# A change to a kernel

A Trainium2 kernel in raw Bass. Each change is traced through the code before it is run; then its result is given, and at the end why.

## The inputs

From the reference program:

~~~python
kernel_name = 'mk_gnn_preln_d4_gnn_r8_d6eeb2'
~~~

The reference program's inputs, by name, type and shape:

~~~text
x: float32 [1250, 512]
src: int32 [21250]
dst: int32 [21250]
edge_attr_128: float32 [21250, 128]
edge_weight: float32 [21250]
edge_weight1: float32 [21250, 1]
L0_gnn_W_self: float32 [512, 512]
L0_gnn_W_neigh: float32 [512, 512]
L0_gnn_bias: float32 [512]
L0_gnn_gamma: float32 [512]
L0_gnn_beta: float32 [512]
L1_gnn_W1: float32 [512, 256]
L1_gnn_b1: float32 [256]
L1_gnn_W2: float32 [256, 512]
L1_gnn_b2: float32 [512]
L2_gnn_W1: float32 [512, 640]
L2_gnn_b1: float32 [512]
L2_gnn_W2: float32 [512, 512]
L2_gnn_b2: float32 [512]
L2_gnn_W_ih: float32 [1536, 512]
L2_gnn_W_hh: float32 [1536, 512]
L2_gnn_b_ih: float32 [1536]
L2_gnn_b_hh: float32 [1536]
L2_gnn_gamma: float32 [512]
L2_gnn_beta: float32 [512]
L2_gnn_run_mean: float32 [512]
L2_gnn_run_var: float32 [512]
L3_gnn_W: float32 [512, 512]
L3_gnn_b: float32 [512]
~~~

## The kernel

This version passes the check below. Parts that the changes do not touch are left out, as marked.

~~~python
from contextlib import ExitStack
import numpy as np
import concourse.bass as bass
from concourse import mybir
F32 = mybir.dt.float32
I32 = mybir.dt.int32
F32R = mybir.dt.float32r
BF16 = mybir.dt.bfloat16
ALU = mybir.AluOpType
ACT = mybir.ActivationFunctionType
AX_X = mybir.AxisListType.X
P = 128
N = 1250
E = 21250
# ... lines 15 to 17 left out
NT = -(-N // P)
KT = D // P
LAST = N - (NT - 1) * P
JV = E // P
REST = E - JV * P
COL = 8
J = -(-(JV + 1) // COL) * COL
PAIR = 2 * P
CELLS = NT * NT
CELL_CHUNKS = (E + CELLS * (P - 1)) // P
CELL_CHUNKS = -(-CELL_CHUNKS // 8) * 8
DST_PAIRS = -(-((E + NT * (PAIR - 1)) // PAIR) // 4) * 4
DST_CHUNKS = 2 * DST_PAIRS
AW = CELLS * P
SPARE = 2
# ... lines 33 to 42 left out
def build_gnn(nc, x_in, src_in, dst_in, attr_in, w_in, w1_in, w_self, w_neigh, b0, gamma0, beta0,
              w1_1, b1_1, w2_1, b2_1, w1_2, b1_2, w2_2, b2_2, w_ih, w_hh, b_ih, b_hh,
              gamma2, beta2, mean2, var2, w_3, b_3, out):
    cell_rows = nc.dram_tensor("cell_rows", (P * (CELL_CHUNKS + SPARE), 4), F32, kind="Internal").ap()
    dst_rows = nc.dram_tensor("dst_rows", (P * (DST_CHUNKS + SPARE), EW), F32, kind="Internal").ap()
    p_rows = nc.dram_tensor("p_rows", (NT * P, D), F32, kind="Internal").ap()
    stored_blocks = ["w1h", "hh0", "hh1", "hh2", "w3"]
# ... lines 50 to 53 left out
    ys_dram = nc.dram_tensor("ys", (P, NT * D), F32, kind="Internal").ap()
    adj3_dram = nc.dram_tensor("adj3", (P, AW), F32, kind="Internal").ap()
    w1e_dram = nc.dram_tensor("wt_w1e", (P, D), F32, kind="Internal").ap()
    with ExitStack() as ctx:
        def sb(name, shape, dt=F32):
            return ctx.enter_context(nc.sbuf_tensor(name, shape, dt))
        def sem(name):
            return ctx.enter_context(nc.semaphore(name))
# ... lines 62 to 71 left out
        adj = arena[:, 0:2 * AW]
# ... lines 73 to 82 left out
        cellm = free[:, 0:CELL_CHUNKS * 4].rearrange("p (c w) -> p c w", c=CELL_CHUNKS)
        pay1 = sb("pay1", [P, J, 4])
        idx1 = sb("idx1", [P, J], I32)
        idx2 = sb("idx2", [P, J], I32)
        pay2 = sb("pay2", [P, J, 2])
# ... lines 88 to 99 left out
        tabf = sb("tabf", [P, 4])
        places_at = sb("places_at", [1, CELL_CHUNKS + DST_PAIRS], I32)
        cell_at = places_at[:, 0:CELL_CHUNKS]
        dst_at = places_at[:, CELL_CHUNKS:]
        gidx = sb("gidx", [P, GROUP], I32)
        pb = [ctx.enter_context(nc.psum_tensor(f"pb{n}", [P, 512], F32)) for n in range(8)]
        adj3 = adj.rearrange("p (m c d) -> p m c d", m=2, c=CELLS)
# ... lines 107 to 119 stand in the diff
            a = xf[:, cursor[0]:cursor[0] + words]
            cursor[0] += words
            return a if dt is F32 else a.bitcast(dt)
# ... lines 123 to 139 stand in the diff
        endp = temp(B1)
        offs = temp(B1)
        pidx = temp(3)
        cmp_t = temp(B1)
        assert cursor[0] <= NT * D
        assert GROUP * P + GROUP // 2 * 3 * P <= arena.shape[1] - 3 * AW
        spare = arena[:, 3 * AW:]
# ... lines 147 to 155 left out
        b2_wide = hf[:, 2 * KT * D:2 * KT * D + D].rearrange("p (k f) -> p k f", k=KT)
        c_out = hf[:, 2 * KT * D + D:2 * KT * D + 2 * D]
        b2_col = vec[:, 0, 0:KT]
        early = adj[:, 0:6 * D].rearrange("p (b f) -> p b f", b=6)
# ... lines 160 to 170 left out
        gru_w = adj[:, low.shape[1]:low.shape[1] + 6 * KT * D].rearrange("p (b k f) -> p b k f", b=6, k=KT)
        gru_end = low.shape[1] + 6 * KT * D
        acur = [gru_end]
        def adj_part(words):
            a = adj[:, acur[0]:acur[0] + words]
            acur[0] += words
# ... lines 177 to 179 left out
        erow_i = erow.bitcast(I32)
# ... lines 181 to 189 left out
        assert acur[0] <= 2 * CELLS * P
        at3 = gru_end + 6 * D
        assert at3 >= parts3.shape[1] and at3 + 2 * NT * P <= vec2_start
        adj_part3 = adj[:, at3:at3 + 2 * NT * P].rearrange("p (b s d) -> p b s d", b=2, s=NT)
        b1_v, bx_v, by_v, bz_v, bw_v, cr_v, cz_v, cn_v = (vec2[:, k] for k in range(8))
# ... lines 195 to 207 stand in the diff
        sorted_all = sem("sorted_all")
        vec_folded = sem("vec_folded")
        x1_ready = sem("x1_ready")
        square_ready, root_ready = sem("square_ready"), sem("root_ready")
        sums_clear = sem("sums_clear")
        for_act, act_read = sem("for_act"), sem("act_read")
        for_dve, dve_read = sem("for_dve"), sem("dve_read")
        pool_passed = sem("pool_passed")
        c_scattered = [sem(f"c_scattered{k}") for k in range(COL)]
# ... lines 217 to 219 left out
        e_scattered = [sem(f"e_scattered{k}") for k in range(COL)]
# ... lines 221 to 228 left out
        b2_loaded, b2_ready = sem("b2_loaded"), sem("b2_ready")
# ... lines 230 to 251 left out
        w1e_loaded = sem("w1e_loaded")
        vec2_loaded = sem("vec2_loaded")
        gate_in, gate_out = sem("gate_in"), sem("gate_out")
        x_done = sem("x_done")
# ... lines 256 to 262 stand in the diff
            act_jobs += [("w", n, k) for k in range(5 if n == 0 else KT)]
            if name[0:2] == "ih":
                act_jobs += [("m", third, k) for k in range(KT)] + [("c", third)]
        for t in range(NT + 1):
# ... lines 267 to 269 left out
        for t in range(NT):
            h1_jobs += ([("h1T", t + 1)] if t + 1 < NT else []) + [("g1", t)]
        act_jobs += h1_jobs + [("a1T", t) for t in range(NT)]
        act_jobs += [("h2T", t) for t in range(NT)]
# ... lines 274 to 280 stand in the diff
                order += ([(a, t + 2)] if t + 2 < NT else []) + [(y, t)]
            return order
        dve_jobs += [("y0", t) for t in range(NT)]
        dve_jobs += [("x1", t) for t in range(NT)] + sums_then("a1", "y1")
        dve_jobs += [("p2", t) for t in range(NT)]
        for t in range(NT):
            dve_jobs += [("r", t), ("z", t), ("hn", t), ("in", t)]
        dve_jobs += sums_then("agg3", "y3")
        V = numbered(dve_jobs)
# ... lines 290 to 298 left out
        def act_bank(job):
            return pb[A[job] % 4]
        def dve_bank(job):
            return pb[4 + V[job] % 4]
# ... lines 303 to 305 left out
        def store_weights(sp, n):
            sp.wait_ge(act_read, wj[n])
            if n == 0:
                sp.dma_start(w1e_dram, tiles[:, 0]).then_inc(wt_stored[0], 16)
# ... lines 310 to 328 stand in the diff
            for k in range(6):
                sp.dma_start(dz[:, k * part:(k + 1) * part], h.rearrange("p t d -> p (t d)")[:, 0:part]).then_inc(zeroed, 16)
            for n, (name, third) in enumerate(blocks):
                if n >= 2:
                    sp.wait_ge(for_act, wj[n - 2])
                wide = DE + D if name == "w1h" else D
                raw = raw_src[name]
# ... lines 336 to 342 stand in the diff
                if blocks[n - 2][0][0:2] == "ih":
                    gate = blocks[n - 2][1]
                    sp.wait_ge(act_read, A[("c", gate)] + 1)
                    sp.dma_start(wt_dram[f"m{gate}"], m_out.rearrange("p k f -> p (k f)")).then_inc(m_stored, 16)
                    sp.dma_start(c_dram[gate], c_out).then_inc(m_stored, 16)
            sp.wait_ge(b2_ready, 1)
            for k, v in enumerate((b0, gamma0, beta0)):
                sp.dma_start(vec[:, k], v.rearrange("(a f) -> a f", a=1).to_broadcast([P, D])).then_inc(vec_loaded, 16)
# ... lines 351 to 355 left out
            for t in range(1, NT + 2):
# ... lines 357 to 359 left out
                if t >= 2:
                    sp.wait_ge(dve_read, V[("ys", t - 2)] + 1)
                    sp.dma_start(ys_dram[:, (t - 2) * D:(t - 1) * D], ye[:, t % 2]).then_inc(ye_stored[t % 2], 16)
            sp.wait_ge(for_dve, V[("ys", NT - 1)] + 1)
# ... lines 364 to 366 left out
            for k in range(COL):
                sp.wait_ge(c_scattered[k], 16 * (J // COL))
            sp.dma_start(free[:, 0:CELL_CHUNKS * 4],
                         cell_rows.rearrange("(p c) w -> p (c w)", p=P)[:, 0:CELL_CHUNKS * 4]).then_inc(cells_loaded, 16)
# ... lines 371 to 373 left out
            sp.wait_ge(block_added, CELL_CHUNKS)
# ... lines 375 to 390 left out
            def edge_turn(i, last):
                for q in range(2):
                    for k in range(4 * q, 4 * q + 4):
                        sp.wait_ge(e_scattered[k], 16 * i)
                    if not last or q == 0:
                        sp.dma_start(ering[:, 4 * q:4 * q + 4, 0:DE],
                                     edge_v[:, bass.ds(COL * i + 4 * q, 4), :]).then_inc(e_loaded[q], 16)
                    else:
                        k = JV - COL * i
                        sp.dma_start(ering[:, 4:k, 0:DE], edge_v[:, COL * i + 4:JV, :]).then_inc(e_loaded[q], 16)
                        sp.dma_start(ering[0:REST, k, 0:DE], attr_in[JV * P:E, :]).then_inc(e_loaded[q], 16)
# ... lines 402 to 411 left out
            sp.wait_ge(for_dve, V[("a1", NT - 1)] + 1)
            sp.dma_start(b1_v, b1_2.rearrange("(a f) -> a f", a=1).to_broadcast([P, D])).then_inc(b1_loaded, 16)
            for v, row in ((bx_v, b_ih[0:D]), (by_v, b_ih[D:2 * D]), (bz_v, b_ih[2 * D:3 * D]),
                           (bw_v, b_hh[2 * D:3 * D]), (sc_v, gamma2), (sh_v, beta2)):
                sp.dma_start(v, row.rearrange("(a f) -> a f", a=1).to_broadcast([P, D])).then_inc(vec2_loaded, 16)
# ... lines 417 to 420 left out
            sp.dma_start(vec[:, 0], b_hh[0:D].rearrange("(a f) -> a f", a=1).to_broadcast([P, D])).then_inc(vec2_loaded, 16)
            sp.dma_start(vec[:, 1], b_hh[D:2 * D].rearrange("(a f) -> a f", a=1).to_broadcast([P, D])).then_inc(vec2_loaded, 16)
# ... lines 423 to 429 left out
            for t in range(NT):
# ... lines 431 to 434 left out
                sp.wait_ge(dve_read, V[("p2", t)] + 1)
# ... lines 436 to 444 left out
            sp.dma_start(vec[:, 0], mean2.rearrange("(a f) -> a f", a=1).to_broadcast([P, D])).then_inc(vec2_loaded, 16)
            sp.dma_start(vec[:, 1], var2.rearrange("(a f) -> a f", a=1).to_broadcast([P, D])).then_inc(vec2_loaded, 16)
            sp.dma_start(vec[:, 2], b_3.rearrange("(a f) -> a f", a=1).to_broadcast([P, D])).then_inc(vec_loaded, 16)
# ... lines 448 to 463 left out
        def _(pool):
            def passed():
                pool.sem_inc(pool_passed, 1)
            nc.gpsimd.memset(srci, 0)
# ... lines 468 to 474 stand in the diff
            nc.gpsimd.affine_select(out=ident[:], in_=ident[:], compare_op=ALU.is_equal, fill=0.0, base=0,
                                    pattern=[[1, P]], channel_multiplier=-1).then_inc(const_ready, 1)
            nc.gpsimd.affine_select(out=tri, in_=tri, compare_op=ALU.is_gt, fill=0.0, base=0,
# ... lines 478 to 501 stand in the diff
                for q in range(TURN // 2):
                    pool.wait_ge(dst_hot, TURN // 2 * i + q + 1)
                    passed()
                    hot = ohd(2 * q, 2)
                    nc.gpsimd.tensor_tensor(hot[:, :, 1:3], hot[:, :, 0:1].to_broadcast([P, 2, 2, P]),
                                            cellm[:, bass.ds(TURN * i + 2 * q, 2), 2:4].unsqueeze(3).to_broadcast([P, 2, 2, P]),
                                            ALU.mult).then_inc(weighted, 1)
            weights_turn(0)
# ... lines 510 to 515 stand in the diff
                c = COL * i + 4 * q
                for k in range(4 * q, 4 * q + 4):
                    at_least(pool, e_scattered[k], 16 * i)
                passed()
                nc.gpsimd.tensor_copy(ering[:, 4 * q:4 * q + 4, DE:DE + 2], pay2[:, c:c + 4, :]).then_inc(e_ready, 1)
                pool.wait_ge(e_loaded[q], 16 * i + (32 if i == turns - 1 and q else 16))
                passed()
# ... lines 523 to 533 left out
            def gather_turn(i):
                for q in range(4):
                    at_least(pool, summed, GROUP * i + 2 * q - 6)
                    pool.wait_ge(erow_landed[q // 2], 16 * i + 16)
                    passed()
                    nc.gpsimd.tensor_copy(gidx[:, 2 * q:2 * q + 2], erow_i[:, 2 * q:2 * q + 2, DE]).then_inc(g_ready, 1)
                    pool.wait_ge(g_ready, 4 * i + q + 1)
                    passed()
# ... lines 542 to 546 left out
                gather_turn(i)
        @block.scalar
        def _(act):
            def copy_job(job, dst, src=None):
# ... lines 551 to 556 stand in the diff
                    act.wait_ge(wt_stored[m % 2], 16 * (m // 2 + 1) + (16 if m % 2 == 0 else 0))
                elif m >= 0:
                    act.wait_ge(for_act, A[("c", blocks[m][1])] + 1)
                for k in range(KT):
# ... lines 561 to 572 left out
            def one_hot_sources():
                def turn(i):
                    for q in range(TURN // 2):
                        at_least(act, block_done, TURN * i + 2 * q - 6)
                        for k in (2 * q, 2 * q + 1):
                            ins = nc.scalar.activation(ohs[:, k], iota1[:], ACT.Abs,
                                                       bias=cellm[:, bass.ds(TURN * i + k, 1), 0:1].rearrange("p a w -> p (a w)"))
                        ins.then_inc(src_distance, 1)
# ... lines 581 to 586 left out
            def root(job, ap):
                act.wait_ge(square_ready, ROOT[job] + 1)
# ... lines 589 to 592 left out
            for t in range(NT):
                if t >= 2:
                    act.wait_ge(for_dve, V[("ys", t - 2)] + 1)
# ... lines 596 to 609 left out
            for t in range(NT):
# ... lines 611 to 620 left out
                if t == 2 * KT - 1:
                    act.wait_ge(for_dve, V[("y0", NT - 1)] + 1)
# ... lines 623 to 644 left out
            def turned1(t):
                if t >= 2:
                    act.wait_ge(for_dve, V[("y1", t - 2)] + 1)
# ... lines 648 to 655 left out
            act.wait_ge(for_dve, V[("a1", NT - 1)] + 1)
            for t in range(NT):
                if t >= 2:
                    act.wait_ge(for_dve, V[("p2", t - 2)] + 1)
# ... lines 660 to 664 left out
            def turned_copy(c, k):
                act.wait_ge(turned, c + 1)
                at_least(act, edge_mm, c - 3)
                nc.scalar.copy(erowT[:, k % 4], pb[k % 2][:, 0:P]).then_inc(turned_read, 1)
# ... lines 669 to 695 left out
            def copies(t):
                if t >= 2:
                    act.wait_ge(for_dve, V[("in", t - 2)] + 1)
                copy_job(("r2T", t), r2T[t % 2])
                copy_job(("hgT", t), hgT[t % 2])
            def high_matrix(t):
                act.wait_ge(adj3_loaded[t % 2], 16 * (t // 2 + 1))
                if t >= 2:
                    act.wait_ge(for_dve, V[("agg3", t - 2)] + 1)
                nc.scalar.copy(a3[:, t % 2, 0], adj_part3[:, t % 2]).then_inc(high3, 1)
            def high_rows(k):
                act.wait_ge(h_ready, 2 * NT + k + 1)
                nc.scalar.copy(h3[:, 0, k], h[:, k]).then_inc(high3, 1)
            copies(0)
            for t in range(NT):
# ... lines 711 to 715 left out
                if t == NT - 1:
                    act.wait_ge(for_dve, V[("in", t)] + 1)
# ... lines 718 to 728 left out
            def turned3(t):
                if t >= 2:
                    act.wait_ge(for_dve, V[("y3", t - 2)] + 1)
# ... lines 732 to 738 left out
        def _(pe):
# ... lines 740 to 742 left out
            def to_dve(job):
                at_least(pe, dve_read, V[job] - 3)
                return dve_bank(job)
            def turn_tile(job, tile):
                b = to_act(job)
                k = tile.shape[-1] // P
                for q in range(k):
                    ins = nc.tensor.transpose(b[:, q * P:(q + 1) * P], tile[:, q * P:(q + 1) * P], ident[:])
                ins.then_inc(for_act, 1)
            def sort_products(job, cols):
                b = to_dve(job)
                nc.tensor.matmul(b[:, 0:cols], tri, ptot[:, 0:cols], start=True, stop=True)
                nc.tensor.matmul(b[:, 128:128 + cols], onesq, ptot[:, 0:cols], start=True, stop=True).then_inc(for_dve, 1)
            def linear(job, parts, wide):
                b, done = (to_dve(job), for_dve) if job in V else (to_act(job), for_act)
                n = sum(x.shape[1] for x, _ in parts)
                m = 0
                for x, w in parts:
                    for k in range(x.shape[1]):
                        ins = nc.tensor.matmul(b[:, 0:wide], x[:, k], w[:, k], start=m == 0, stop=m == n - 1)
                        m += 1
                ins.then_inc(done, 1)
            def turn_weights(n):
                pe.wait_ge(raw_loaded[n % 2], 16 * (n // 2 + 1))
                for k in range(5 if n == 0 else KT):
                    b = to_act(("w", n, k))
                    f = (k * P) % 640
# ... lines 770 to 782 stand in the diff
                    pe.wait_ge(w2_loaded, 16)
                    pe.wait_ge(b2_ready, 1)
                    pe.wait_ge(act_read, wj[n])
                    for k in range(KT + 1):
                        job = ("m", gate, k) if k < KT else ("c", gate)
                        b = to_act(job)
                        for o in range(KT):
                            left = w2_raw[:, o, k * P:(k + 1) * P] if k < KT else b2_wide[:, o]
                            ins = nc.tensor.matmul(b[:], left, ws[:, n % 2, o], start=o == 0, stop=o == KT - 1)
                        ins.then_inc(for_act, 1)
            pe.wait_ge(sorted_all, 1)
            b = to_dve("tables")
            nc.tensor.matmul(b[0:1, 0:P], tabf[:, 0:1], ident[:], start=True, stop=True)
            nc.tensor.matmul(b[0:1, P:2 * P], tabf[:, 1:2], ident[:], start=True, stop=True)
            nc.tensor.matmul(b[0:1, 2 * P:3 * P], tabf[:, 2:3], ident[:], start=True, stop=True)
            nc.tensor.matmul(b[0:1, 3 * P:4 * P], tabf[:, 3:4], ident[:], start=True, stop=True).then_inc(for_dve, 1)
# ... lines 799 to 822 left out
            def sum_neighbours(job, blocks_of, rows_of, wide):
                b = to_dve(job)
                for s in range(NT):
                    ins = nc.tensor.matmul(b[:, 0:wide], blocks_of[:, s], rows_of[:, s, 0:wide],
                                           start=s == 0, stop=s == NT - 1)
                ins.then_inc(for_dve, 1)
            def sum0(t, tiles_of):
                b = to_dve(("y0", t))
                for s in tiles_of:
                    ins = nc.tensor.matmul(b[:], matrix(0, t)[:, s], ws[:, s // KT, s % KT] if s < 2 * KT else h[:, s],
                                           start=s == 0, stop=s == NT - 1)
                if tiles_of[-1] == NT - 1:
                    ins.then_inc(for_dve, 1)
            def degrees(m):
                pe.wait_ge(deg_ready, m + 1)
                b = to_act(f"deg{m}")
                for t in range(NT):
                    ins = nc.tensor.matmul(b[:, t:t + 1], deg_parts[:, m, t], ones[:], start=True, stop=True)
                ins.then_inc(for_act, 1)
            pe.wait_ge(block_added, CELL_CHUNKS)
# ... lines 843 to 870 left out
            def turn1(t):
                pe.wait_ge(dve_read, V[("a1", t)] + 1)
# ... lines 873 to 891 left out
            pe.wait_ge(dve_read, V[("p2", NT - 1)] + 1)
# ... lines 893 to 947 left out
            def sum_neighbours3(t):
                b = to_dve(("agg3", t))
                pe.wait_ge(low3, A_LOW3[t])
                for k in range(NT):
                    if t == 0:
                        pe.wait_ge(low3, k + 2)
                    for left, right in ((0, 0), (0, 1), (1, 0)):
                        ins = nc.tensor.matmul(b[:], a3[:, t % 2, left, k], h3[:, right, k], start=k == 0 and left + right == 0,
                                               stop=k == NT - 1 and left == 1)
                ins.then_inc(for_dve, 1)
            def turn3(t):
                pe.wait_ge(dve_read, V[("agg3", t)] + 1)
# ... lines 960 to 971 left out
        def _(dve):
            chain = [0]
            def link(ins):
                chain[0] += 1
# ... lines 976 to 999 stand in the diff
                ohb, csb = oh[:, 0:buckets], cs[:, 0:buckets]
                link(vtt(ohb, iob[:, 0:buckets].unsqueeze(2).to_broadcast([P, buckets, J]),
                         bucket_of.unsqueeze(1).to_broadcast([P, buckets, J]), ALU.is_equal))
                flat_oh = ohb.rearrange("p b j -> p (b j)")
                flat_cs = csb.rearrange("p b j -> p (b j)")
                link(nc.vector.tensor_tensor_scan(flat_cs, flat_oh, flat_oh, 0.0, ALU.add, ALU.max))
                link(nc.vector.tensor_copy(pcum[:, 0:buckets], csb[:, :, J - 1]))
                nc.vector.tensor_copy(ptot[:, 0:1], pcum[:, 0:1])
                vtt(ptot[:, 1:buckets], pcum[:, 1:buckets], pcum[:, 0:buckets - 1],
                    ALU.subtract).then_inc(totals_ready, 1)
                b = dve_bank(job)
                dve.wait_ge(for_dve, V[job] + 1)
                link(vts(cnts[:, 0:buckets], b[:, 128:128 + buckets], float(unit - 1), None, ALU.add))
                link(nc.vector.tensor_copy(cnti[:, 0:buckets], cnts[:, 0:buckets]))
                link(vts(cnti[:, 0:buckets], cnti[:, 0:buckets], unit.bit_length() - 1, None, ALU.arith_shift_right))
                link(nc.vector.tensor_copy(nsup[:, 0:buckets], cnti[:, 0:buckets]))
                link(nc.vector.tensor_tensor_scan(endp[:, 0:buckets], nsup[:, 0:buckets], nsup[:, 0:buckets], 0.0,
                                                  ALU.add, ALU.max))
                link(vtt(offs[:, 0:buckets], endp[:, 0:buckets], nsup[:, 0:buckets], ALU.subtract))
                link(vts(offs[:, 0:buckets], offs[:, 0:buckets], float(unit), None, ALU.mult))
                link(nc.vector.memset(offs[:, buckets - 1:buckets], float(chunks * P)))
                link(vtt(offs[:, 0:buckets], offs[:, 0:buckets], b[:, 0:buckets], ALU.add))
                link(vtt(offs[:, 0:buckets], offs[:, 0:buckets], pcum[:, 0:buckets], ALU.subtract))
                link(vtt(offs[:, 0:buckets], offs[:, 0:buckets], ptot[:, 0:buckets], ALU.add))
                ins = vts(offs[:, 0:buckets], offs[:, 0:buckets], -1.0, None, ALU.add)
                ins.then_inc(dve_read, 1)
                dve.wait_ge(dve_read, V[job] + 1)
                for lo in range(0, J, width):
                    c = slice(lo, lo + width)
                    part = sel[:, 0:buckets * width].rearrange("p (b j) -> p b j", b=buckets)
                    for q in range(buckets):
                        ins = vstt(part[:, q], csb[:, q, c], offs[:, q:q + 1], ohb[:, q, c], ALU.add, ALU.mult)
                    link(ins)
                    link(nc.vector.tensor_reduce(sum_a[:, c], part.rearrange("p b j -> p j b"), AX_X, ALU.add))
                    link(nc.vector.tensor_copy(t_i[:, c], sum_a[:, c]))
                    link(vts(t_j[:, c], t_i[:, c], 7, None, ALU.arith_shift_right))
                    link(vts(t_i[:, c], t_i[:, c], P - 1, None, ALU.bitwise_and))
                    link(nc.vector.tensor_copy(sum_a[:, c], t_i[:, c]))
                    link(nc.vector.tensor_copy(sum_b[:, c], t_j[:, c]))
                    link(vstt(sum_a[:, c], sum_a[:, c], float(chunks + SPARE), sum_b[:, c], ALU.mult, ALU.add))
                    nc.vector.tensor_copy(idx[:, c], sum_a[:, c]).then_inc(ready, 1)
# ... lines 1041 to 1048 stand in the diff
            nc.vector.memset(adj[:, 6 * D:], 0.0)
            b = dve_bank("tables")
            dve.wait_ge(for_dve, V["tables"] + 1)
            link(nc.vector.tensor_copy(cell_at, b[0:1, 0:CELL_CHUNKS]))
            nc.vector.tensor_copy(dst_at, b[0:1, 3 * P:3 * P + DST_PAIRS]).then_inc(dve_read, 1)
            dve.wait_ge(dve_read, V["tables"] + 1)
            def inverse_root(job, ap, square):
                square.then_inc(square_ready, 1)
                dve.wait_ge(root_ready, ROOT[job] + 1)
                link(nc.vector.reciprocal(ap, ap))
            def layernorm(job, dst, src):
                link(nc.vector.bn_stats(stats[:], src))
                link(nc.vector.bn_aggr(one_mv[:], stats[:]))
                inverse_root(job, one_rstd[:], vts(one_rstd[:], one_mv[:, 1:2], LN_EPS, None, ALU.add))
                link(vts(dst, src, one_mv[:, 0:1], one_rstd[:], ALU.subtract, ALU.mult))
            def read(job, emit):
                dve.wait_ge(for_dve, V[job] + 1)
                emit(dve_bank(job)).then_inc(dve_read, 1)
                dve.wait_ge(dve_read, V[job] + 1)
            dve.wait_ge(vec_loaded, 48)
            def norm0(t):
# ... lines 1070 to 1074 left out
                vts(he[:, t % 4], he[:, t % 4], 0.0, None, ALU.max).then_inc(he_ready, 1)
# ... lines 1076 to 1091 left out
            def hots(i, q):
                at_least(dve, block_done, TURN * i + 2 * q - 6)
                vtt(ohd(2 * q, 2)[:, :, 0], iota1[:].unsqueeze(1).to_broadcast([P, 2, P]),
                    cellm[:, bass.ds(TURN * i + 2 * q, 2), 1:2].to_broadcast([P, 2, P]), ALU.is_equal).then_inc(dst_hot, 1)
# ... lines 1096 to 1100 left out
            def add_block(i, k, at):
# ... lines 1102 to 1105 left out
                vtt(cell, pb[k % 4][:, 0:3 * P].rearrange("p (m d) -> p m d", m=3), cell, ALU.add).then_inc(block_added, 1)
# ... lines 1107 to 1122 left out
            dve.wait_ge(block_added, CELL_CHUNKS)
# ... lines 1124 to 1126 left out
            for t in range(NT):
                ins = degree(0, t)
            ins.then_inc(deg_ready, 1)
# ... lines 1130 to 1138 left out
            for t in range(NT):
# ... lines 1140 to 1149 left out
                vstt(xs[:, t], y, one_rstd[:], xs[:, t], ALU.mult, ALU.add).then_inc(step, 1)
                dve.wait_ge(step, chain[0])
                dve.sem_inc(y_used, 1)
# ... lines 1153 to 1155 left out
                vts(mv[:, t, 0:1], mv[:, t, 0:1], rstd[:, t:t + 1], -1.0, ALU.mult, ALU.mult).then_inc(norm_ready, 1)
                if t < 4:
                    ins = degree(1, 6 + t)
                    if t == 3:
                        ins.then_inc(deg_ready, 1)
# ... lines 1161 to 1167 left out
            for t in range(NT):
# ... lines 1169 to 1171 left out
                vts(x, x, 0.0, dinv[:, t:t + 1], ALU.max, ALU.mult).then_inc(x1_ready, 1)
# ... lines 1173 to 1179 left out
            for t in range(NT):
# ... lines 1181 to 1188 left out
                vts(h[:, t], h[:, t], 0.0, None, ALU.max).then_inc(h_ready, 1)
# ... lines 1190 to 1196 left out
            vtt(by_v, by_v, vec[:, 1], ALU.add).then_inc(vec_folded, 1)
            dve.wait_ge(sums_clear, 1)
            def message(i, k):
                dve.wait_ge(edge_mm, GROUP * i + k + 1)
                dve.wait_ge(g_landed[k], 16 * i + 16)
                vtt(rows[:, k], e_bank(k)[:], rows[:, k], ALU.add).then_inc(msg_added, 1)
            def low(i, k):
                dve.wait_ge(high_ready, GROUP * i + k + 1)
                vstt(low_part[:, k % 4], rows[:, k], 0.0, high[:, k % 4].bitcast(F32), ALU.max, ALU.subtract).then_inc(msg_ready, 1)
            def add_sums(i, q):
# ... lines 1207 to 1211 left out
                vtt(tile, pb[4 + q % 2][:], tile, ALU.add).then_inc(sums_added, 1)
# ... lines 1213 to 1235 left out
            def low_matrix(t):
                dve.wait_ge(high3, A_LOW3[t])
                vtt(a3[:, t % 2, 1], adj_part3[:, t % 2], a3[:, t % 2, 0].bitcast(F32), ALU.subtract).then_inc(low3, 1)
            def low_rows(k):
                dve.wait_ge(high3, k + 2)
                vtt(h3[:, 1, k], h[:, k], h3[:, 0, k].bitcast(F32), ALU.subtract).then_inc(low3, 1)
            for t in range(NT):
                r, z, n, m = (gates[:, k] for k in range(4))
                count = deg[:, t:t + 1]
                for gate, name, c_v, b_v in ((r, "r", cr_v, bx_v), (z, "z", cz_v, by_v)):
                    read((name, t), lambda b: vstt(gate, c_v, count, b[:], ALU.mult, ALU.add))
                    vtt(gate, gate, b_v, ALU.add).then_inc(gate_in, 1)
# ... lines 1248 to 1260 left out
                vtt(n, n, m, ALU.add).then_inc(gate_in, 1)
# ... lines 1262 to 1270 left out
                vts(h[:, t], h[:, t], 0.0, None, ALU.max).then_inc(h_ready, 1)
# ... lines 1272 to 1282 left out
            for t in range(NT):
# ... lines 1284 to 1288 left out
                vtt(xs[:, t], xs[:, t], vec[:, 2], ALU.add).then_inc(x_done, 1)
# ... lines 1290 to 1308 left out
~~~

## The check

Each version is built for the chip and then run in the instruction-level simulator with its race detector on. The run must end, and the outputs must be finite and agree with the reference within bounds. A version can fail by a data race, a semaphore race, a deadlock, NaN or inf, wrong values, a read of memory that it has not written, or a refusal by the build. The simulator fills memory that was never written with NaN and refuses most reads of bytes that still belong to an earlier tile.

## Change 1, to the kernel above

~~~diff
--- before.py
+++ after.py
@@ -107,13 +107,27 @@
         wst = g[:, 0:2 * KT * 640].rearrange("p (b k f) -> p b k f", b=2, k=KT)
         B1 = CELLS + 1
         B2 = NT + 1
-        THIRD = J // 3
-        assert THIRD % COL == 0
-        SW = B1 * J // 2
-        oh = adj[:, 0:SW].bitcast(BF16).rearrange("p (b j) -> p b j", b=B1)
-        cs = adj[:, SW:2 * SW].bitcast(BF16).rearrange("p (b j) -> p b j", b=B1)
-        sel = adj[:, 2 * SW:2 * SW + B1 * THIRD]
-        assert 2 * SW + B1 * THIRD <= 2 * AW and B2 * J <= B1 * THIRD
+        SPAN = 512 // B1
+        SPANS = -(-J // SPAN)
+        O_PARTS = [0, 9, 18, 27, SPANS]
+        BATCHES = [0, 1, 3, 7, 14, 24, SPANS]
+        scur = [0]
+        def sort_part(words, dt=F32):
+            a = adj[:, scur[0]:scur[0] + words]
+            scur[0] += words
+            return a if dt is F32 else a.bitcast(dt)
+        oh1 = sort_part(B1 * J // 2, BF16).rearrange("p (j b) -> p j b", j=J)
+        picked = sort_part(2 * SPAN * B1).rearrange("p (a j b) -> p a j b", a=2, j=SPAN)
+        row_of = sort_part(SPANS * P // 2, BF16).rearrange("p (g m) -> p g m", g=SPANS)
+        later = sort_part((P + SPANS) // 2 + 1, BF16)
+        below = sort_part(P // 2, BF16)
+        ones_b = sort_part(P // 2, BF16)
+        base_b = sort_part(B1 + 1, BF16)
+        base_hi, base_lo = base_b[:, 0:B1], base_b[:, B1 + 1:2 * B1 + 1]
+        oh = sort_part(B2 * J // 2, BF16).rearrange("p (b j) -> p b j", b=B2)
+        cs = sort_part(B2 * J // 2, BF16).rearrange("p (b j) -> p b j", b=B2)
+        sel = sort_part(B2 * J)
+        assert scur[0] <= 2 * AW
         xf = xs.rearrange("p t d -> p (t d)")
         cursor = [0]
         def temp(words, dt=F32):
@@ -123,17 +137,20 @@
         srci, dsti = temp(J, I32), temp(J, I32)
         t_i = temp(J, I32)
         t_j = temp(J, I32)
-        st_f, dt_f, cell_f = temp(J), temp(J), temp(J)
+        st_f, dt_f = temp(J), temp(J)
         cell_b = temp(J // 2).bitcast(BF16)
         dt_b = temp(J // 2).bitcast(BF16)
         wt_t, w1t_t = temp(J), temp(J)
         sum_a, sum_b = temp(J), temp(J)
         iob = temp(52).bitcast(BF16)
-        iob_f = temp(104)
+        iob_f = temp(J)
         tri = temp(P)
         onesq = temp(P)
-        ptot = temp(B1)
-        pcum = temp(B1)
+        ptot = temp(B2)
+        pcum = temp(B2)
+        before = temp(B1)
+        base_i = temp(B1, I32)
+        base_t = temp(B1, I32)
         cnts = temp(B1)
         cnti = temp(B1, I32)
         nsup = temp(B1)
@@ -195,13 +212,20 @@
         sc_v, sh_v = free[:, 0:D], free[:, D:2 * D]
         ering = sb("ering", [P, COL, EW])
         loaded = sem("loaded")
+        ends_loaded = sem("ends_loaded")
         edges_loaded = sem("edges_loaded")
+        iota_ready = sem("iota_ready")
+        sort_const = sem("sort_const")
+        hot1_ready = sem("hot1_ready")
+        weights_copied = sem("weights_copied")
+        base_ready = sem("base_ready")
         raw_loaded = [sem(f"raw_loaded{k}") for k in range(2)]
         wt_stored = [sem(f"wt_stored{k}") for k in range(2)]
         vec_loaded = sem("vec_loaded")
         const_ready = sem("const_ready")
         zero_ready = sem("zero_ready")
         zeroed = sem("zeroed")
+        cells_zeroed = sem("cells_zeroed")
         step = sem("step")
         totals_ready = sem("totals_ready")
         order_ready = [sem(f"order_ready{k}") for k in range(2)]
@@ -256,7 +280,7 @@
         stored = sem("stored")
         blocks = [("w1h", 0), ("hh0", 0), ("hh1", 1), ("hh2", 2), ("w3", 0), ("ih0", 0), ("ih1", 1), ("ih2", 2),
                   ("neigh", 0), ("self", 0)]
-        PREFIX2_AFTER = 8
+        PREFIX2_AFTER = 5
         DINV_AFTER = 5
         act_jobs = []
         for n, (name, third) in enumerate(blocks):
@@ -274,7 +298,7 @@
         act_jobs += [(kind, t) for t in range(NT) for kind in ("r2T", "hgT")]
         act_jobs += [("agg3T", t) for t in range(NT)]
         A = numbered(act_jobs)
-        dve_jobs = ["prefix1", "prefix2", "tables"] + [("ys", t) for t in range(NT)]
+        dve_jobs = ["before", "total"] + [("slot", g) for g in range(SPANS)] + ["prefix2", "tables"] + [("ys", t) for t in range(NT)]
         def sums_then(a, y):
             order = [(a, 0), (a, 1)]
             for t in range(NT):
@@ -310,19 +334,19 @@
             sp.dma_start(wt_dram[blocks[n][0]], ws[:, n % 2].rearrange("p k f -> p (k f)")).then_inc(wt_stored[n % 2], 16)
         @block.sync
         def _(sp):
-            def column(dst, src1d):
-                sp.dma_start(dst[:, 0:JV], src1d[0:JV * P].rearrange("(p j) -> p j", j=JV)).then_inc(edges_loaded, 16)
-                sp.dma_start(dst[0:REST, JV:JV + 1], src1d[JV * P:E].rearrange("(p j) -> p j", j=1)).then_inc(edges_loaded, 16)
+            def column(dst, src1d, done):
+                sp.dma_start(dst[:, 0:JV], src1d[0:JV * P].rearrange("(p j) -> p j", j=JV)).then_inc(done, 16)
+                sp.dma_start(dst[0:REST, JV:JV + 1], src1d[JV * P:E].rearrange("(p j) -> p j", j=1)).then_inc(done, 16)
             sp.wait_ge(const_ready, 1)
-            column(srci, src_in)
-            column(dsti, dst_in)
-            column(wt_t, w_in)
-            column(w1t_t, w1_in.rearrange("e a -> (e a)"))
+            column(srci, src_in, ends_loaded)
+            column(dsti, dst_in, ends_loaded)
+            column(wt_t, w_in, edges_loaded)
+            column(w1t_t, w1_in.rearrange("e a -> (e a)"), edges_loaded)
+            sp.wait_ge(zero_ready, 1)
+            zc = (CELL_CHUNKS + SPARE) * 4
+            sp.dma_start(cell_rows.rearrange("(p c) w -> p (c w)", p=P), h.rearrange("p t d -> p (t d)")[:, 0:zc]).then_inc(cells_zeroed, 16)
             for k in range(KT):
                 sp.dma_start(b2_col[:, k:k + 1], b2_2[k * P:(k + 1) * P].rearrange("(p a) -> p a", a=1)).then_inc(b2_loaded, 16)
-            sp.wait_ge(zero_ready, 1)
-            zc = (CELL_CHUNKS + SPARE) * 4
-            sp.dma_start(cell_rows.rearrange("(p c) w -> p (c w)", p=P), h.rearrange("p t d -> p (t d)")[:, 0:zc]).then_inc(zeroed, 16)
             zd = (DST_CHUNKS + SPARE) * EW
             part = zd // 6
             dz = dst_rows.rearrange("(p c) w -> p (c w)", p=P)
@@ -336,7 +360,7 @@
                 sp.dma_start(wst[:, n % 2, :, 0:wide],
                              raw[third * D:(third + 1) * D, :].rearrange("(o p) f -> p o f", p=P)).then_inc(raw_loaded[n % 2], 16)
                 if n == 3:
-                    sp.wait_ge(zeroed, 16 * 7)
+                    sp.wait_ge(zeroed, 16 * 6)
                     sp.dma_start(w2_raw, w2_2.rearrange("(o p) f -> p o f", p=P)).then_inc(w2_loaded, 16)
                 if 1 <= n <= len(stored_blocks):
                     store_weights(sp, n - 1)
@@ -468,7 +492,10 @@
             nc.gpsimd.memset(dsti, NT * P)
             nc.gpsimd.memset(wt_t, 0.0)
             nc.gpsimd.memset(w1t_t, 0.0).then_inc(const_ready, 1)
-            nc.gpsimd.memset(h, 0.0).then_inc(zero_ready, 1)
+            nc.gpsimd.iota(iob_f, [[1, J]], base=0, channel_multiplier=0,
+                           allow_small_or_imprecise_dtypes=True)
+            nc.gpsimd.iota(pidx, [[P, 3]], base=0, channel_multiplier=1,
+                           allow_small_or_imprecise_dtypes=True).then_inc(iota_ready, 1)
             nc.gpsimd.memset(ident[:], 1.0).then_inc(const_ready, 1)
             nc.gpsimd.memset(tri, 1.0).then_inc(const_ready, 1)
             pool.wait_ge(const_ready, 3)
@@ -478,24 +505,20 @@
                                     pattern=[[1, P]], channel_multiplier=-1).then_inc(const_ready, 1)
             nc.gpsimd.iota(iota1[:], [[1, P]], base=1, channel_multiplier=0,
                            allow_small_or_imprecise_dtypes=True).then_inc(const_ready, 1)
-            nc.gpsimd.iota(iob_f, [[1, 104]], base=0, channel_multiplier=0,
-                           allow_small_or_imprecise_dtypes=True).then_inc(const_ready, 1)
-            nc.gpsimd.iota(pidx, [[P, 3]], base=0, channel_multiplier=1,
-                           allow_small_or_imprecise_dtypes=True).then_inc(const_ready, 1)
             nc.gpsimd.memset(onesq, 1.0).then_inc(const_ready, 1)
             nc.gpsimd.memset(ones[:], 1.0).then_inc(const_ready, 1)
-            pool.wait_ge(zeroed, 16 * 7)
-            pool.wait_ge(b2_loaded, 16 * KT)
+            pool.wait_ge(cells_zeroed, 16)
             passed()
-            nc.gpsimd.tensor_copy(b2_wide, b2_col.unsqueeze(2).to_broadcast([P, KT, P])).then_inc(b2_ready, 1)
+            pool.wait_ge(weights_copied, 1)
+            passed()
             def scatter_cells(c):
                 at_least(pool, c_scattered[c % COL], 16 * (c // COL))
                 passed()
                 nc.gpsimd.indirect_dma_start(cell_rows[:, :], bass.IndirectOffsetOnAxis(idx1[:, c:c + 1], 0),
                                              pay1[:, c, :], None).then_inc(c_scattered[c % COL], 16)
-            for part in range(3):
-                pool.wait_ge(order_ready[0], part + 1)
-                for c in range(part * THIRD, (part + 1) * THIRD):
+            for n in range(len(BATCHES) - 1):
+                pool.wait_ge(order_ready[0], n + 1)
+                for c in range(SPAN * BATCHES[n], min(SPAN * BATCHES[n + 1], J)):
                     scatter_cells(c)
             pool.wait_ge(cells_loaded, 16)
             def weights_turn(i):
@@ -510,6 +533,8 @@
             with pool.Fori(1, CELL_CHUNKS // TURN) as i:
                 weights_turn(i)
             pool.wait_ge(order_ready[1], 1)
+            passed()
+            pool.wait_ge(zeroed, 16 * 6)
             turns = J // COL
             nc.gpsimd.memset(ering[:, :, DE + 2:EW], 0.0).then_inc(e_ready, 1)
             def scatter_edges(i, q):
@@ -551,6 +576,9 @@
                 act.wait_ge(for_act, A[job] + 1)
                 b = act_bank(job)
                 nc.scalar.copy(dst, b[:, 0:src] if src else b[:]).then_inc(act_read, 1)
+            act.wait_ge(edges_loaded, 16 * 4)
+            nc.scalar.copy(pay1[:, :, 2], wt_t)
+            nc.scalar.copy(pay1[:, :, 3], w1t_t).then_inc(weights_copied, 1)
             for n in range(len(blocks)):
                 m = n - 2
                 if 0 <= m < len(stored_blocks):
@@ -770,13 +798,40 @@
                     for o in range(KT):
                         ins = nc.tensor.transpose(b[:, o * P:(o + 1) * P], wst[:, n % 2, o, f:f + P], ident[:])
                     ins.then_inc(for_act, 1)
-            pe.wait_ge(const_ready, 10)
-            pe.wait_ge(totals_ready, 1)
-            sort_products("prefix1", B1)
+            def columns(g):
+                return min(SPAN, J - SPAN * g)
+            def hot_span(g, n):
+                return oh1[:, SPAN * g:SPAN * g + n].rearrange("p j b -> p (j b)")
+            def count_span(g):
+                n = columns(g) * B1
+                for job, left in (("before", later[:, SPANS - 1 - g:SPANS - 1 - g + P]), ("total", ones_b)):
+                    ins = nc.tensor.matmul(dve_bank(job)[:, 0:n], left, hot_span(g, columns(g)), start=g == 0, stop=g == SPANS - 1)
+                    if g == SPANS - 1:
+                        ins.then_inc(for_dve, 1)
+            def rank_span(g):
+                b = to_dve(("slot", g))
+                n = columns(g)
+                nc.tensor.matmul(b[:, 0:n * B1], below, hot_span(g, n), start=True, stop=False)
+                for k in range(1, n):
+                    nc.tensor.matmul(b[:, k * B1:n * B1], ones_b, hot_span(g, n - k), start=False, stop=False)
+                for part in (base_hi, base_lo):
+                    ins = nc.tensor.matmul(b[:, 0:n * B1], row_of[:, g], part.unsqueeze(1).to_broadcast([P, n, B1]),
+                                           start=False, stop=part is base_lo)
+                ins.then_inc(for_dve, 1)
+            pe.wait_ge(sort_const, 1)
+            for q in range(len(O_PARTS) - 1):
+                pe.wait_ge(hot1_ready, q + 1)
+                for g in range(O_PARTS[q], O_PARTS[q + 1]):
+                    count_span(g)
+            pe.wait_ge(const_ready, 8)
+            pe.wait_ge(base_ready, 1)
             for n in range(len(blocks)):
+                if n <= len(stored_blocks):
+                    for g in range(4 * n, 4 * n + 4 if n < len(stored_blocks) else SPANS):
+                        rank_span(g)
                 turn_weights(n)
                 if n == PREFIX2_AFTER:
-                    pe.wait_ge(totals_ready, 2)
+                    pe.wait_ge(totals_ready, 1)
                     sort_products("prefix2", B2)
                 if blocks[n][0][0:2] == "ih":
                     gate = blocks[n][1]
@@ -976,24 +1031,77 @@
                 ins.then_inc(step, 1)
                 dve.wait_ge(step, chain[0])
             vts, vtt, vstt = nc.vector.tensor_scalar, nc.vector.tensor_tensor, nc.vector.scalar_tensor_tensor
-            dve.wait_ge(const_ready, 10)
-            dve.wait_ge(edges_loaded, 16 * 8)
-            link(nc.vector.tensor_copy(iob, iob_f))
-            link(vts(t_i, srci, 7, None, ALU.arith_shift_right))
-            link(nc.vector.tensor_copy(st_f, t_i))
+            hz = h.rearrange("p t d -> p (t d)")
+            zc = (CELL_CHUNKS + SPARE) * 4
+            nc.vector.memset(hz[:, 0:zc], 0.0)
+            nc.vector.memset(hz[:, zc:], 0.0).then_inc(zero_ready, 1)
+            nc.vector.memset(ones_b, 1.0)
+            dve.wait_ge(iota_ready, 1)
+            nc.vector.tensor_copy(iob, iob_f[:, 0:104])
+            vts(below, iob_f[:, 0:P], pidx[:, 0:1], None, ALU.is_gt)
+            vts(later[:, 0:SPANS + P], iob_f[:, 0:SPANS + P], float(SPANS), None, ALU.is_ge)
+            link(vts(row_of, iob_f[:, 0:SPANS].unsqueeze(2).to_broadcast([P, SPANS, P]), pidx[:, 0:1], None, ALU.is_equal))
+            dve.sem_inc(sort_const, 1)
+            dve.wait_ge(ends_loaded, 16 * 4)
+            vts(t_i, srci, 7, None, ALU.arith_shift_right)
             link(vts(t_j, dsti, 7, None, ALU.arith_shift_right))
+            nc.vector.tensor_copy(st_f, t_i)
             link(nc.vector.tensor_copy(dt_f, t_j))
-            link(nc.vector.tensor_copy(dt_b, dt_f))
-            link(vstt(cell_f, dt_f, float(NT), st_f, ALU.mult, ALU.add))
-            link(nc.vector.tensor_copy(cell_b, cell_f))
-            link(vts(t_i, srci, P - 1, None, ALU.bitwise_and))
-            link(nc.vector.tensor_copy(st_f, t_i))
-            link(vts(pay1[:, :, 0], st_f, 1.0, -1.0, ALU.add, ALU.mult))
+            link(vstt(cell_b, dt_f, float(NT), st_f, ALU.mult, ALU.add))
+            for q in range(len(O_PARTS) - 1):
+                c = slice(SPAN * O_PARTS[q], min(SPAN * O_PARTS[q + 1], J))
+                n = c.stop - c.start
+                vtt(oh1[:, c], iob[:, 0:B1].unsqueeze(1).to_broadcast([P, n, B1]),
+                    cell_b[:, c].unsqueeze(2).to_broadcast([P, n, B1]), ALU.is_equal).then_inc(hot1_ready, 1)
+            nc.vector.tensor_copy(dt_b, dt_f)
+            vts(t_i, srci, P - 1, None, ALU.bitwise_and)
             link(vts(t_j, dsti, P - 1, None, ALU.bitwise_and))
+            nc.vector.tensor_copy(st_f, t_i)
             link(nc.vector.tensor_copy(dt_f, t_j))
+            vts(pay1[:, :, 0], st_f, 1.0, -1.0, ALU.add, ALU.mult)
             link(vts(pay1[:, :, 1], dt_f, 1.0, None, ALU.add))
-            nc.vector.tensor_copy(pay1[:, :, 2], wt_t)
-            nc.vector.tensor_copy(pay1[:, :, 3], w1t_t)
+            def whole(b):
+                return b[:, 0:SPAN * B1].rearrange("p (j b) -> p b j", j=SPAN)
+            dve.wait_ge(for_dve, V["before"] + 1)
+            nc.vector.tensor_reduce(before, whole(dve_bank("before")), AX_X, ALU.add).then_inc(dve_read, 1)
+            dve.wait_ge(for_dve, V["total"] + 1)
+            nc.vector.tensor_reduce(cnts, whole(dve_bank("total")), AX_X, ALU.add).then_inc(dve_read, 1)
+            dve.wait_ge(dve_read, V["total"] + 1)
+            link(vts(cnts, cnts, float(P - 1), None, ALU.add))
+            link(nc.vector.tensor_copy(cnti, cnts))
+            link(vts(cnti, cnti, 7, None, ALU.arith_shift_right))
+            link(nc.vector.tensor_copy(nsup, cnti))
+            link(nc.vector.tensor_tensor_scan(endp, nsup, nsup, 0.0, ALU.add, ALU.max))
+            link(vtt(offs, endp, nsup, ALU.subtract))
+            link(nc.vector.memset(offs[:, B1 - 1:B1], float(CELL_CHUNKS)))
+            link(vstt(before, offs, float(P), before, ALU.mult, ALU.add))
+            link(nc.vector.tensor_copy(base_i, before))
+            vts(base_t, base_i, 255, None, ALU.bitwise_and)
+            link(vts(base_i, base_i, 65280, None, ALU.bitwise_and))
+            nc.vector.tensor_copy(base_lo, base_t)
+            nc.vector.tensor_copy(base_hi, base_i).then_inc(base_ready, 1)
+            for n in range(len(BATCHES) - 1):
+                c = slice(SPAN * BATCHES[n], min(SPAN * BATCHES[n + 1], J))
+                for span in range(BATCHES[n], BATCHES[n + 1]):
+                    k = min(SPAN, J - SPAN * span)
+                    dve.wait_ge(for_dve, V[("slot", span)] + 1)
+                    vtt(picked[:, span % 2, 0:k], dve_bank(("slot", span))[:, 0:k * B1].rearrange("p (j b) -> p j b", j=k),
+                        oh1[:, SPAN * span:SPAN * span + k], ALU.mult).then_inc(dve_read, 1)
+                    dve.wait_ge(dve_read, V[("slot", span)] + 1)
+                    link(nc.vector.tensor_reduce(sum_a[:, SPAN * span:SPAN * span + k], picked[:, span % 2, 0:k], AX_X, ALU.add))
+                link(nc.vector.tensor_copy(t_i[:, c], sum_a[:, c]))
+                link(vts(t_j[:, c], t_i[:, c], 7, None, ALU.arith_shift_right))
+                link(vts(t_i[:, c], t_i[:, c], P - 1, None, ALU.bitwise_and))
+                link(nc.vector.tensor_copy(sum_a[:, c], t_i[:, c]))
+                link(nc.vector.tensor_copy(sum_b[:, c], t_j[:, c]))
+                link(vstt(sum_a[:, c], sum_a[:, c], float(CELL_CHUNKS + SPARE), sum_b[:, c], ALU.mult, ALU.add))
+                nc.vector.tensor_copy(idx1[:, c], sum_a[:, c]).then_inc(order_ready[0], 1)
+            for col in range(3):
+                link(vts(cmp_t[:, 0:CELLS], endp[:, 0:CELLS], pidx[:, col:col + 1], None, ALU.is_le))
+                link(nc.vector.tensor_reduce(tabf[:, col:col + 1], cmp_t[:, 0:CELLS], AX_X, ALU.add))
+            link(vts(tabf[:, 0:3], tabf[:, 0:3], float(CELLS - 1), float(P), ALU.min, ALU.mult))
+            dve.wait_ge(b2_loaded, 16 * KT)
+            nc.vector.tensor_copy(b2_wide, b2_col.unsqueeze(2).to_broadcast([P, KT, P])).then_inc(b2_ready, 1)
             nc.vector.tensor_copy(pay2[:].bitcast(I32)[:, :, 0], srci)
             link(vts(pay2[:, :, 1], dt_f, 1.0, -1.0, ALU.add, ALU.mult))
             def places(buckets, bucket_of, chunks, unit, job, idx, tab_cols, width, ready):
@@ -1041,8 +1149,6 @@
                 for n, col in enumerate(tab_cols):
                     link(vts(cmp_t[:, 0:buckets - 1], endp[:, 0:buckets - 1], pidx[:, n:n + 1], None, ALU.is_le))
                     link(nc.vector.tensor_reduce(tabf[:, col:col + 1], cmp_t[:, 0:buckets - 1], AX_X, ALU.add))
-            places(B1, cell_b, CELL_CHUNKS, P, "prefix1", idx1, [0, 1, 2], THIRD, order_ready[0])
-            link(vts(tabf[:, 0:3], tabf[:, 0:3], float(CELLS - 1), float(P), ALU.min, ALU.mult))
             places(B2, dt_b, DST_CHUNKS, PAIR, "prefix2", idx2, [3], J, order_ready[1])
             vts(tabf[:, 3:4], tabf[:, 3:4], float(NT - 1), float(D), ALU.min, ALU.mult).then_inc(sorted_all, 1)
             nc.vector.memset(xs[:, NT - 1], 0.0).then_inc(x_free, 1)
~~~

### Trace

1. The hunks in order.
   - Sort buffers in `adj`: `oh1`, `picked`, `row_of`, `later`, `below`, `ones_b` and `base_b` are new; `oh`, `cs` and `sel` shrink to B2.
   - Temporaries in `xs`: `cell_f` goes, `iob_f` grows to J, `ptot` and `pcum` shrink, and `before`, `base_i`, `base_t` appear.
   - Seven semaphores are added.
   - `PREFIX2_AFTER` goes from 8 to 5, and `dve_jobs` gains "before", "total" and the slots.
   - SP: columns signal `ends_loaded` or `edges_loaded`; the cell zeroing moves ahead of the b2 loads under `cells_zeroed`; the w2 wait becomes `16 * 6`.
   - Pool: the `iob_f` and `pidx` iotas move ahead of the `ident` memset, the `h` memset and the `b2_wide` copy leave, and scatters run by `BATCHES`.
   - ACT fills `pay1[:, :, 2]` and `pay1[:, :, 3]`.
   - PE counts and ranks by matmul.
   - DVE does the new constants, one-hots, base, slots, table columns and `b2_wide`.

2. Sizes. NT=10, CELLS=100, B1=101, B2=11, JV=166, J=168, CELL_CHUNKS=272, SPAN=5 and SPANS=34, whose last span has 3 columns. The `adj` parts are 8484+1010+2176+82+64+64+102+924+924+1848 = 15678 words, against 25600. The temporaries grow by 64+303-168-180 = 19 words, from 3239 to 3258; `xs` holds NT*D. `later` has 164 elements and needs 162. `base_b` has 204 and needs 202. `iob_f` has 168 and is read to 162.

3. Is the ranking arithmetic right? `later[:, 33-g : 33-g+P]` holds 1 where 33-g+m >= 34, so m > g. Partition m of "before" therefore counts spans below m. `below` gives m > p, the earlier partitions of the same column. For k = 1 to n-1, `b[:, k * B1:n * B1]` receives columns shifted by k, so column 3 gains columns 2, 1 and 0. `row_of[:, g]` selects partition g's base for every output row. The result is the 0-based rank plus the base. The old trailing -1 has no counterpart and needs none, because this rank is exclusive.

4. Do padding edges and bf16 hold? Padding has dst 1280 and src 0, hence cell 100 and base 272*128 = 34816. There are 21504-21250 = 254 pads, within SPARE*P = 256. Positions stay below 35072. `base_hi` is a multiple of 256 with quotient at most 136, exact in bf16, and `base_lo` is at most 255, also exact. The cell numbers 0 to 100 and the one-hots are exact, and PSUM adds in fp32.

5. Banks. "before" is V=0 in pb4, "total" V=1 in pb5, slot 0 V=2 in pb6, slot 2 V=4 in pb4, slot 33 V=35 in pb7, prefix2 V=36 in pb4, tables V=37 in pb5. The two interleaved count groups use different banks, so one group's first-matmul clear cannot hit the other's bits, as the Trainium skill's PSUM page describes. Slot 2 waits for `dve_read` 1, the "before" read; slot 33 waits for 32; prefix2 waits for 33. Within a slot, the `start=True` matmul covers all n*B1 columns and the rest accumulate.

6. Can these waits hang? PE issues slots 0-3 at n=0, 16-19 at n=4 and 20-33 at n=5, then prefix2. DVE consumes slots 0 to 33 in that order and waits for no Pool event there. `for_dve` reaches 36 after the slots and 37 after prefix2, matching `V[job] + 1`. `totals_ready` now rises once and PE waits for 1. `const_ready` loses two iotas and is 8: the input memsets, ident, tri, two selects, iota1, onesq and ones. `ends_loaded` and `edges_loaded` each collect four DMAs, 64. No cycle appears.

7. DVE chain. `row_of` is linked before `sem_inc(sort_const)`, and its in-order predecessors `ones_b`, `below` and `later` are finished by then. `t_i` is unlinked, but the following linked `t_j` finishes after it. `dt_b` reads `dt_f` before a linked instruction and only then is `dt_f` rewritten. Each slot waits for its own `dve_read` before reducing `picked`. `base_lo` precedes `base_hi`, which raises `base_ready`. These reads close.

8. Pool and ACT. Does a scatter read unfinished `pay1`? Columns 0 and 1 come from DVE before `order_ready[0]`; columns 2 and 3 come from ACT before `weights_copied`. Pool waits for both and for `cells_zeroed`. Batches cover 0:5, 5:15, 15:35, 35:70, 70:120 and 120:168, six increments. Before `xs` is reused, ACT's reads of `wt_t` precede its weight copies, which PE needs before prefix2, which DVE needs before `x_free`.

9. `b2_wide` now lacks a `zeroed` wait. It sits at `hf` words 4096:4608 if D=512, and `hf` is apparently `h`. The dst zeroing reads `h[0:part]` with part = 186*EW/6 = 31*EW. The 640-wide weight slot with five 128-column blocks suggests DE=128. EW is left out; with EW=132 the read stops at 4092, below `b2_wide`. A larger EW would overlap. The visible payload needs only DE+2 columns plus a pad, so an overlap cannot be shown.

10. The cell zeroing reads `h[0:1096]`, yet `sp.wait_ge(zeroed, 16 * 6)` no longer counts it before `w2_raw` is written. Does another wait cover it? SP's `for_act` waits lead back to PE, DVE and Pool's constants, none after `cells_zeroed`. `w2_raw` or `m_out` probably lies at those words, but the offsets are left out.
    The six dst DMAs follow it on the same SP queue with 128 partitions each, so on all 16 engines. The Trainium skill's DMA page states that when a later descriptor of a queue on an engine completes, an earlier one has finished reading, though not necessarily writing. The hazard here is against a source read, so the full `zeroed` count closes it on the chip. Whether the race detector credits that rule is not shown.

11. Remaining operands. The `base_hi` broadcast is a 3-D moving operand of n*101 elements onto a 2-D output of equal count; the Trainium skill does not forbid it. The slot product takes one PSUM input and one SBUF input. Edge scatters wait for `zeroed` at 96 after `order_ready[1]`. Table columns read `endp` before prefix2 rewrites it.

12. Weighing. Ranking, counts, banks and slot waits agree. The riskiest access is the reuse of `h` after cell zeroing, closed by `sp.wait_ge(zeroed, 16 * 6)` through same-queue read completion; next is `b2_wide`, which rests on the hidden EW. A data race is the main alternative. The forecast is a pass, with that reservation.

Verdict before the run: it passes the check (chance of passing: 64 in 100).

### Result

The version passed the check. It also gave the right result on a Trainium2 chip.

## Why change 1 passed

A near version failed with a semaphore race:

~~~text
SemaphoreRace: Pool (I-458) waits for semaphore $115 zeroed >= 16, which can be met by SP (I-62) (incremented it to 16) and also by SP (I-71) (incremented it to 96): on hardware the wait may pass after either.
~~~

From that version to this one:

~~~diff
--- before.py
+++ after.py
@@ -226,4 +226,5 @@
         zero_ready = sem("zero_ready")
         zeroed = sem("zeroed")
+        cells_zeroed = sem("cells_zeroed")
         step = sem("step")
         totals_ready = sem("totals_ready")
@@ -344,5 +345,5 @@
             sp.wait_ge(zero_ready, 1)
             zc = (CELL_CHUNKS + SPARE) * 4
-            sp.dma_start(cell_rows.rearrange("(p c) w -> p (c w)", p=P), h.rearrange("p t d -> p (t d)")[:, 0:zc]).then_inc(zeroed, 16)
+            sp.dma_start(cell_rows.rearrange("(p c) w -> p (c w)", p=P), h.rearrange("p t d -> p (t d)")[:, 0:zc]).then_inc(cells_zeroed, 16)
             for k in range(KT):
                 sp.dma_start(b2_col[:, k:k + 1], b2_2[k * P:(k + 1) * P].rearrange("(p a) -> p a", a=1)).then_inc(b2_loaded, 16)
@@ -360,5 +361,5 @@
                              raw[third * D:(third + 1) * D, :].rearrange("(o p) f -> p o f", p=P)).then_inc(raw_loaded[n % 2], 16)
                 if n == 3:
-                    sp.wait_ge(zeroed, 16 * 7)
+                    sp.wait_ge(zeroed, 16 * 6)
                     sp.dma_start(w2_raw, w2_2.rearrange("(o p) f -> p o f", p=P)).then_inc(w2_loaded, 16)
                 if 1 <= n <= len(stored_blocks):
@@ -507,5 +508,5 @@
             nc.gpsimd.memset(onesq, 1.0).then_inc(const_ready, 1)
             nc.gpsimd.memset(ones[:], 1.0).then_inc(const_ready, 1)
-            pool.wait_ge(zeroed, 16)
+            pool.wait_ge(cells_zeroed, 16)
             passed()
             pool.wait_ge(weights_copied, 1)
@@ -534,5 +535,5 @@
             pool.wait_ge(order_ready[1], 1)
             passed()
-            pool.wait_ge(zeroed, 16 * 7)
+            pool.wait_ge(zeroed, 16 * 6)
             turns = J // COL
             nc.gpsimd.memset(ering[:, :, DE + 2:EW], 0.0).then_inc(e_ready, 1)
~~~

The scatters into `cell_rows` may start only once its zeroing DMA has landed; otherwise late zeros could wipe scattered rows. Before those scatters Pool no longer waits for all the zeroing, so the easy break is a wait for one DMA out of several. `pool.wait_ge(cells_zeroed, 16)` keeps it right: only the cell DMA increments `cells_zeroed`, so 16 has one meaning.

In the near version that DMA and the six `dst_rows` DMAs all raised `zeroed`, up to 112, and Pool waited for 16. The message says the wait could be met by SP (I-62), which brought it to 16, and also by SP (I-71), which brought it to 96. I-62 is likely the cell DMA and I-71 likely the fifth `dst_rows` DMA. The message gives the one-meaning rule, and the Trainium skill's DMA page agrees: completion is not FIFO per issuing engine, and DMAs sharing a semaphore can fill each other's count.

The kernel before the change shared `zeroed` safely, because Pool and SP waited for the full `16 * 7`. The remaining waits are again for a full total, `16 * 6`, matching the six DMAs left on it; keeping `16 * 7` would have waited for ever. The near version on a chip: not run.

The trace in hindsight. The forecast was right. Two details are false. In step 2, `base_b` needs 203 elements, not 202, because `base_lo` is `base_b[:, B1 + 1:2 * B1 + 1]`; its 204 still suffice. In steps 9 and 12, `b2_wide` does not rest on the hidden EW: DVE writes it after slot 33, which PE issues after `turn_weights(4)`, and the raw load that this waits for is issued by SP only after `sp.wait_ge(zeroed, 16 * 6)`, so the dst zeroing has ended whether or not the words overlap. The size and sort checks in steps 2 to 7 decided it, and their recounted numbers hold (15678 words, 3258 words, `for_dve` 36, `const_ready` 8).

Step 8 noted that Pool waits for `cells_zeroed`, but never asked why it is separate from `zeroed`, which is the near version's fault; step 12 ranked reuse of `h` as riskiest instead. Step 9 rested on guesses for D, DE, EW and `hf`, and step 10 on the hidden place of `w2_raw`. The result settles that the checker found no race at either place; whether the buffers overlap stays unprinted. The moving operand of step 11 built and ran.

To carry over. When a change replaces a wait for a semaphore's full total with a wait for one of several DMAs, check that each increment the new wait does not count is ordered after the wait or after the increments it counts, and recount the totals in the waits that remain.
